# A change to a kernel

A Trainium2 kernel in raw Bass for eight cores. Each change is traced through the code before it is run; then its result is given, and at the end why.

## The inputs

From the reference program:

~~~python
kernel_name = 'mk_prb_d1_jaxref_1024_d7de15'
~~~

The reference program's inputs, by name, type and shape, before any split over the cores:

~~~text
L0_attn_x: float32 [4, 4096, 1024]
L0_attn_Wq: float32 [1024, 1024]
L0_attn_bq: float32 [1024]
L0_attn_Wk: float32 [1024, 1024]
L0_attn_bk: float32 [1024]
L0_attn_Wv: float32 [1024, 1024]
L0_attn_bv: float32 [1024]
L0_attn_Wo: float32 [1024, 1024]
L0_attn_bo: float32 [1024]
L0_attn_W1: float32 [1024, 4096]
L0_attn_b1: float32 [4096]
L0_attn_W2: float32 [4096, 1024]
L0_attn_b2: float32 [1024]
L0_attn_g1: float32 [1024]
L0_attn_beta1: float32 [1024]
L0_attn_g2: float32 [1024]
L0_attn_beta2: float32 [1024]
L0_ffn_W1: float32 [8, 1024, 4096]
L0_ffn_b1: float32 [8, 4096]
L0_ffn_W2: float32 [8, 4096, 1024]
L0_ffn_b2: float32 [8, 1024]
~~~

## The kernel

This version passes the check below. Parts that the changes do not touch are left out, as marked.

~~~python
import numpy as np
import concourse.bass as bass
import concourse.mybir as mybir
from concourse.bass_utils import run_bass_kernel_spmd
F32 = mybir.dt.float32
BF16 = mybir.dt.bfloat16
I32 = mybir.dt.int32
U32 = mybir.dt.uint32
AF = mybir.ActivationFunctionType
OP = mybir.AluOpType
AXX = mybir.AxisListType.X
D = 1024
KC = 8
NPAIR = 8
# ... lines 15 to 17 left out
NGOWN = 16
# ... lines 19 to 25 left out
KB = 1024
BIG, SMALL, NBIG, NSMALL = 512, 256, 4, 3
PAR_ROWS = NBIG * BIG + NSMALL * SMALL
SLOT_ROWS = 2 * PAR_ROWS
NSLOT = 2 * (NBIG + NSMALL)
def large(par, i):
    return par * PAR_ROWS + i * BIG, 4
def small(par, i):
    return par * PAR_ROWS + NBIG * BIG + i * SMALL, 2
SLOTS = [large(0, 0), large(0, 1), large(0, 2), small(0, 0),
# ... lines 36 to 42 left out
W_ROWS = NEXP * 16 * 128
# ... lines 44 to 63 left out
class Mem:
# ... lines 65 to 74 left out
    def dram(self):
# ... lines 76 to 89 left out
        self.bq_pp = dt("bq_pp", [128, KC])
        self.bv_pp = dt("bv_pp", [128, KC])
# ... lines 92 to 97 left out
        self.e2_c = dt("e2_c", [16, NPAIR * 128])
# ... lines 99 to 104 left out
    def sb(self, name, shape, dtype, off, end):
        per = int(np.prod(shape[1:])) * mybir.dt.size(dtype)
        assert off % 32 == 0 and off + per <= end, (name, off, per, end)
        assert self.base + off + per <= SBUF_TOP, (name, off, per)
        return self.nc.alloc_sbuf_tensor_at(name, list(shape), dtype, offset=self.base + off)
    def sbuf(self):
        sb = self.sb
        self.ring = sb("ring", [128, NU * 2048], BF16, 0, 128 * KB)
        self.wk_sb = sb("wk_sb", [128, KC * D], BF16, 0, 16 * KB)
        self.wv_sb = sb("wv_sb", [128, KC * D], BF16, 16 * KB, 32 * KB)
        self.xt = [sb(f"xt{i}", [128, D], F32, (32 + 4 * i) * KB, 56 * KB) for i in range(6)]
        self.kmax = [sb(f"kmax{i}", [128, D], F32, (56 + 4 * i) * KB, 64 * KB) for i in range(2)]
        at = (96, 100, 104, 108, 88, 92)
        self.xr = [sb(f"xr{i}", [128, D], F32, at[i] * KB, (at[i] + 4) * KB) for i in range(NXR)]
        self.row1 = sb("row1", [128, 3 * D], F32, 112 * KB, 124 * KB)
        self.lnb = [sb(f"lnb{i}", [128, D], BF16, (124 + 2 * i) * KB, 128 * KB) for i in range(2)]
        self.xntm = sb("xntm", [128, NGOWN * D], BF16, 64 * KB, 96 * KB)
        self.xo = [sb(f"xo{i}", [128, D], BF16, (96 + 2 * i) * KB, 104 * KB) for i in range(4)]
        self.xoT = [sb(f"xoT{i}", [128, D], BF16, (104 + 2 * i) * KB, 108 * KB) for i in range(2)]
        self.ktm = [sb(f"ktm{i}", [128, D], BF16, (108 + 2 * i) * KB, 112 * KB) for i in range(2)]
        self.vtm = [sb(f"vtm{i}", [128, D], BF16, (112 + 2 * i) * KB, 116 * KB) for i in range(2)]
        self.ksum = sb("ksum", [128, D], F32, 116 * KB, 120 * KB)
        self.hf = sb("hf", [128, FFC * 1024], BF16, 64 * KB, 128 * KB)
        self.q_sb = [sb(f"q_sb{i}", [128, KC * 512], BF16, (128 + 8 * i) * KB, 160 * KB)
                     for i in range(4)]
        self.he = sb("he", [128, FFC * BIG], BF16, 128 * KB, 160 * KB)
        self.rt = [sb(f"rt{i}", [128, D], F32, (128 + 4 * i) * KB, 160 * KB) for i in range(8)]
        self.wq_sb = sb("wq_sb", [128, KC * D], BF16, 160 * KB, 176 * KB)
        self.g_sb = sb("g_sb", [128, NPAIR * D], BF16, 160 * KB, 176 * KB)
# ... lines 134 to 140 stand in the diff
        self.ye = [sb(f"ye{i}", [128, 4 * 512], F32, (184 + 8 * i) * KB, 200 * KB)
                   for i in range(2)]
        self.b2s = sb("b2s", [128, D], F32, 200 * KB, 204 * KB)
        self.c_bf = [sb("c_bf0", [128, 4 * D], BF16, 160 * KB, 168 * KB),
                     sb("c_bf1", [128, 4 * D], BF16, 176 * KB, 184 * KB)]
        self.b2_row = sb("b2_row", [128, D], F32, 168 * KB, 172 * KB)
        self.g2_row = sb("g2_row", [128, D], F32, 172 * KB, 176 * KB)
        self.be2_row = sb("be2_row", [128, D], F32, 200 * KB, 204 * KB)
        at = (184, 188, 192, 196, 160, 164, 176, 180)
        self.xa = [sb(f"xa{i}", [128, D], F32, at[i] * KB, (at[i] + 4) * KB) for i in range(8)]
        r = 120 * KB
        e = 128 * KB
        self.cmp = sb("cmp", [128, 752], F32, r, e)
        self.t9 = sb("t9", [128, 144], F32, r + 3008, e)
        self.oh = sb("oh", [128, 128], BF16, r + 3584, e)
        self.rk = sb("rk", [128, 256], F32, r + 3840, e)
        self.pa = sb("pa", [128, 128], F32, r + 4864, e)
        self.pb = sb("pb", [128, 128], F32, r + 5376, e)
        self.hu = sb("hu", [128, 64], F32, r + 5888, e)
# ... lines 160 to 162 left out
        s = 192 * KB
        e = 204 * KB
        self.e2_sb = sb("e2_sb", [16, NPAIR * 128], BF16, s, e)
        self.m_sb = sb("m_sb", [128, NPAIR * 128], BF16, s + 2048, e)
# ... lines 167 to 170 left out
        self.ksbd = sb("ksbd", [128, NPAIR * 16], BF16, s + 11264, e)
        self.ones_f = sb("ones_f", [128, 128], F32, s + 11520, e)
        s = 204 * KB
# ... lines 174 to 177 left out
        self.bq_sb = sb("bq_sb", [128, KC], F32, s + 928, e)
        self.bv_sb = sb("bv_sb", [128, KC], F32, s + 960, e)
# ... lines 180 to 185 left out
        self.nmr = sb("nmr", [128, NGOWN], F32, s + 1888, e)
        self.xn01 = sb("xn01", [128, 2 * NGOWN], F32, s + 1952, e)
        self.pos = sb("pos", [128, 2 * NGOWN], I32, s + 2080, e)
# ... lines 189 to 194 left out
        self.lnv = sb("lnv", [128, 16], F32, s + 3712, e)
        self.lnr0 = sb("lnr0", [128, 16], F32, s + 3776, e)
        self.lnt = sb("lnt", [128, 16], F32, s + 3840, e)
        self.lnr = sb("lnr", [128, 16], F32, s + 3904, e)
    def sems(self):
        al = self.nc.alloc_semaphore
        self.dve_own = al("dve_own")
# ... lines 202 to 204 left out
        self.wk_in = al("wk_in")
# ... lines 206 to 214 left out
        self.xn_rdy = al("xn_rdy")
# ... lines 216 to 233 left out
        self.g_mm = al("g_mm")
# ... lines 235 to 249 left out
        self.l1_v = al("l1_v")
        self.l1_r0 = al("l1_r0")
# ... lines 252 to 256 left out
        self.c_st = [al("c_st0"), al("c_st1")]
# ... lines 258 to 284 left out
NQ = 4 * KC
NBLK = 16
# ... lines 287 to 293 left out
def ffn_unit_free(m, j):
    hb, u = divmod(j, 32)
    if u < 16:
        return m.fh_mm, hb * 64 + 4 * u + 4
    half, v = divmod(u - 16, 8)
    return m.fy_mm, hb * FFN_Y + half * 16 + 8 + v + 1
def moe_unit_in(m, s, u):
    return m.w_in[u], 16 * (s + 1)
def ffn_unit_in(m, j):
    return m.w_in[j % FFN_RING], 16 * (NSLOT + j // FFN_RING + 1)
def q_chunks(g):
    tt, i = g // 4 - 1, g % 4
    if tt < 0 or tt > 3 or i == 3:
        return []
    return [tt * KC + n for n in range(3 * i, min(3 * i + 3, KC))]
def xr_in(m, blk):
    s = blk % NXR
    return m.x_in[s], 16 * ((NG - s + NXR - 1) // NXR + blk // NXR + 1)
def xa_at(blk):
# ... lines 313 to 318 stand in the diff
    return buf.rearrange("p (k t) -> p k t", t=width)[:, :, first:first + 128]
def gpsimd_unit(m, g, bound, s, u):
    if s:
        g.wait_ge(*moe_unit_free(m, s - 1, u))
    c = s * 16 + u % 16
    g.indirect_dma_start(
        out=ring_at(m, u), out_offset=None, in_=m.ew1u if u < 16 else m.ew2u,
        in_offset=bass.IndirectOffsetOnAxis(ap=m.idx[:, c:c + 1].bitcast(U32), axis=0),
        bounds_check=bound, oob_is_err=False).then_inc(m.w_in[u], 16)
def gpsimd_ffn_unit(m, g, j):
    if j < FFN_RING:
        g.wait_ge(*moe_unit_free(m, NSLOT - 1, j))
    else:
        g.wait_ge(*ffn_unit_free(m, j - FFN_RING))
    u = j % 32
    src = m.f1u if u < 16 else m.f2u
    g.dma_start(out=ring_at(m, j % FFN_RING),
                in_=src[(u % 16) * 128:(u % 16 + 1) * 128, :]).then_inc(m.w_in[j % FFN_RING], 16)
def gpsimd_b1(m, g, s):
    if s >= 2:
        g.wait_ge(m.eh_rl, (s - 1) * FFC)
    g.indirect_dma_start(
        out=m.b1s[s % 2][:], out_offset=None, in_=m.eb1_pp,
        in_offset=bass.IndirectOffsetOnAxis(ap=m.idb[:, s:s + 1].bitcast(U32), axis=0)
    ).then_inc(m.b1_in[s % 2], 16)
def gpsimd_b2(m, g, s):
    if s:
# ... lines 346 to 351 stand in the diff
    ).then_inc(m.b2_in, 16)
def gpsimd_ksum(m, g, i):
    g.wait_ge(m.k_rdy, i + 1)
    if i == 0:
        g.tensor_copy(m.ksum[:], m.ktm[0][:]).then_inc(m.ks_acc, 1)
    else:
        g.wait_ge(m.ks_acc, i)
        g.tensor_add(m.ksum[:], m.ksum[:], m.ktm[i % 2][:]).then_inc(m.ks_acc, 1)
WQ_AT = 0
WO_AT = 20
SCATTER_AT = 22
def gpsimd_scatter(m, g, c):
    i = c % NGOWN
    g.indirect_dma_start(
        out=m.xslot,
        out_offset=bass.IndirectOffsetOnAxis(ap=m.pos[:, c:c + 1].bitcast(U32), axis=0),
        in_=m.xntm[:, i * D:(i + 1) * D], in_offset=None).then_inc(m.scat, 16)
def gpsimd_gather(m, g, blk, par):
    s, n = xa_at(blk)
    c = par * NGOWN + blk
# ... lines 372 to 382 left out
    g.tensor_add(m.xa[s][:], m.xa[s][:], m.be2_row[:]).then_inc(m.xa_b, 1)
def gpsimd_rb(m, g, blk):
    g.wait_ge(m.r_in[blk % 8], 16 * (blk // 8 + 1))
    if blk == 0:
        g.wait_ge(m.row2_in, 16 * 3)
    r = m.rt[blk % 8]
    g.tensor_add(r[:], r[:], m.b2_row[:]).then_inc(m.r_b, 1)
def gpsimd_program(m, g):
    bound = g.to_reg(W_ROWS - 1)
    g.dma_start(out=m.ident[:], in_=m.ident_c).then_inc(m.id_in, 16)
    for src, dst, sem in ((m.wk, m.wk_sb, m.wk_in), (m.wv, m.wv_sb, m.wv_in)):
        for k in range(KC):
            g.dma_start(out=dst[:, k * D:(k + 1) * D],
                        in_=src[k * 128:(k + 1) * 128, :]).then_inc(sem, 16)
        if src is m.wk:
            g.dma_start(out=m.bk_sb[:], in_=m.bk_row).then_inc(m.wk_in, 16)
            g.dma_start(out=m.onesrow[:], in_=m.ones_c[0:1, :]).then_inc(m.wk_in, 16)
    g.dma_start(out=m.e2_sb[:], in_=m.e2_c).then_inc(m.rk_in, 16)
    g.dma_start(out=m.tri[:], in_=m.tri_c).then_inc(m.rk_in, 16)
# ... lines 402 to 409 stand in the diff
            k = i - WO_AT
            g.wait_ge(m.q_mm, NQ)
            g.wait_ge(m.v_mm, NGOWN)
            g.dma_start(out=m.wo_sb[:, k * D:(k + 1) * D],
                        in_=m.wo[k * 128:(k + 1) * 128, :]).then_inc(m.wo_in, 16)
        if i == SCATTER_AT:
            g.wait_ge(m.pos_rdy, 1)
            g.wait_ge(m.zfill, 16 * 11)
        if SCATTER_AT <= i < SCATTER_AT + 8:
            for j in range(4):
                gpsimd_scatter(m, g, 4 * (i - SCATTER_AT) + j)
    g.wait_ge(m.v_mm, NG)
    for u in range(8):
        gpsimd_unit(m, g, bound, 0, u)
    g.wait_ge(m.row1_in, 16)
    g.wait_ge(m.m_rdy, 1)
    for blk in range(NBLK):
# ... lines 427 to 436 stand in the diff
    for k in range(NXR):
        g.wait_ge(m.l1_st[k], 16 * ((NBLK - k + NXR - 1) // NXR))
    for u in range(22, 31):
# ... lines 440 to 450 stand in the diff
    for hb in range(2):
        for u in range(32):
            j = hb * 32 + u + FFN_RING
            if j < N_FFN_U:
                gpsimd_ffn_unit(m, g, j)
            if u < 8:
                gpsimd_rb(m, g, hb * 8 + u)
            if 8 <= u < 12:
                gpsimd_gather(m, g, hb * 8 + u - 8, 0)
                if u > 8:
                    gpsimd_gather(m, g, hb * 8 + u - 9, 1)
                if u > 9:
                    gpsimd_xb(m, g, hb * 8 + u - 10)
        gpsimd_gather(m, g, hb * 8 + 3, 1)
        gpsimd_xb(m, g, hb * 8 + 2)
        gpsimd_xb(m, g, hb * 8 + 3)
        for b in range(4, 8):
            gpsimd_gather(m, g, hb * 8 + b, 0)
# ... lines 469 to 472 left out
        gpsimd_xb(m, g, hb * 8 + 7)
def sync_x(m, y, g):
    s = g % 6
    if g >= 6:
        y.wait_ge(m.xn_rdy, g - 5)
    y.dma_start(out=m.xt[s][:], in_=m.xs[g * 128:(g + 1) * 128, :]).then_inc(m.x_in[s], 16)
def sync_slot_x(m, y, s):
    row, nb = SLOTS[s]
    if s >= 1:
        y.wait_ge(m.xsl_tr, blocks_before(s))
    y.dma_start(out=m.xsl[:, 0:nb * D].rearrange("p (b d) -> p b d", d=D),
                in_=m.xslot[row:row + nb * 128, :].rearrange("(b p) d -> p b d", p=128)
                ).then_inc(m.xsl_in, 16)
def sync_program(m, y):
    sync_x(m, y, 0)
    sync_x(m, y, 1)
    y.dma_start(out=m.cv[:], in_=m.cv_c).then_inc(m.sp_c, 16)
    y.dma_start(out=m.bq_sb[:], in_=m.bq_pp).then_inc(m.sp_c, 16)
# ... lines 491 to 498 stand in the diff
            y.wait_ge(m.zt_rdy, 1)
            y.dma_start(out=m.xslot[i * 512:(i + 1) * 512, :]
                        .rearrange("(b p) d -> p b d", p=128),
                        in_=m.zt[:].unsqueeze(1).to_broadcast([128, 4, D])
                        ).then_inc(m.zfill, 16)
    y.wait_ge(m.kv_mm, NG)
    y.wait_ge(m.ks_acc, NG)
    y.wait_ge(m.xn_tr, NG)
    y.wait_ge(m.scat, 16 * 2 * NGOWN)
    for blk in range(4):
        sync_xr(m, y, blk)
    y.wait_ge(m.m_rdy, 1)
    y.dma_start(out=m.row1[:], in_=m.rows1).then_inc(m.row1_in, 16)
    sync_xr(m, y, 4)
# ... lines 513 to 529 stand in the diff
            y.wait_ge(m.eh_mm, (NSLOT - 1) * FFC)
            y.wait_ge(m.xsl_tr, blocks_before(NSLOT))
            sync_c(m, y, 0)
        row, nb = SLOTS[s]
        for half in range(2):
            y.wait_ge(m.ey_cp, 2 * s + half + 1)
            y.dma_start(out=m.yslot[row:row + nb * 128, half * 512:(half + 1) * 512]
                        .rearrange("(b p) d -> p b d", p=128),
                        in_=m.ye[half][:, 0:nb * 512].rearrange("p (b d) -> p b d", d=512)
                        ).then_inc(m.ye_st[half], 16)
    y.dma_start(out=m.b2_row[:], in_=m.rows2[:, 0:D]).then_inc(m.row2_in, 16)
    y.dma_start(out=m.g2_row[:], in_=m.rows2[:, D:2 * D]).then_inc(m.row2_in, 16)
    y.dma_start(out=m.be2_row[:], in_=m.rows2[:, 2 * D:3 * D]).then_inc(m.row2_in, 16)
    for blk in range(8):
        y.dma_start(out=m.rt[blk][:],
                    in_=m.x1d[blk * 128:(blk + 1) * 128, :]).then_inc(m.r_in[blk], 16)
    for half in range(2):
        y.wait_ge(m.ye_st[half], 16 * NSLOT)
    for blk in range(4):
# ... lines 549 to 551 left out
    for blk in range(4, 12):
# ... lines 553 to 560 left out
    for blk in range(12, NBLK):
        sync_xa(m, y, blk)
    for blk in range(8, NBLK):
# ... lines 564 to 577 left out
def sync_cT_store(m, y, i):
    y.wait_ge(m.l1_T, i + 1)
    tt, b = divmod(i, 4)
    y.dma_start(out=m.cT[tt * 128:(tt + 1) * 128, b * D:(b + 1) * D],
                in_=m.cst[i % 2][:]).then_inc(m.c_st[i % 2], 16)
# ... lines 583 to 594 left out
def xn_lhs(m, k, g):
    if g < NGOWN:
# ... lines 597 to 599 left out
def tensor_xn_T(m, t, bk, g):
    src = m.xntm[:, g * D:(g + 1) * D] if g < NGOWN else m.xo[g % 4][:]
    t.wait_ge(m.xn_rdy, g + 1)
    bk.claim(t, 4)
    for k in range(KC):
        ins = t.transpose(m.psb[4][:, k * 128:(k + 1) * 128], src[:, k * 128:(k + 1) * 128],
                          m.ident[:])
    ins.then_inc(m.xn_tr, 1)
    bk.emptied(4, m.xT_rdy, g + 1)
def tensor_q(m, t, bk, i):
    tt, n = divmod(i, KC)
    if i == 0:
        t.wait_ge(m.wq_in, 16 * KC)
    bk.claim(t, 7)
    for k in range(KC):
        ins = t.matmul(m.ps[7][:], m.wq_sb[:, k * D + n * 128:k * D + (n + 1) * 128],
                       m.xnT[tt % 2][:, k * 512:(k + 1) * 512],
                       start=(k == 0), stop=(k == KC - 1))
    ins.then_inc(m.q_mm, 1)
    bk.emptied(7, m.q_exp, i + 1)
def tensor_kv(m, t, g):
    t.wait_ge(m.k_rdy, g + 1)
    t.wait_ge(m.v_cp, g + 1)
    for p in range(NPAIR):
        sl = slice(p * 128, (p + 1) * 128)
        ins = t.matmul(m.ps[5 + p // 4][:, (p % 4) * 128:(p % 4 + 1) * 128],
# ... lines 626 to 632 stand in the diff
    t.wait_ge(m.zt_rdy, 1)
    for b in (5, 6):
        t.matmul(ps[b][:], m.zt[:, 0:128], m.zt[:, 0:512], start=True, stop=False)
    tensor_xn_T(m, t, bk, 0)
    for g in range(NG):
        if g + 1 < NG:
            tensor_xn_T(m, t, bk, g + 1)
        t.wait_ge(m.xT_rdy, g + 1)
        if g == 0:
            t.wait_ge(m.wk_in, 16 * (KC + 2))
        for hh in range(2):
            bk.claim(t, hh)
        for k in range(KC):
            for hh in range(2):
                t.matmul(ps[hh][:], xn_lhs(m, k, g),
                         m.wk_sb[:, k * D + hh * 512:k * D + (hh + 1) * 512],
                         start=(k == 0), stop=False)
        for hh in range(2):
            ins = t.matmul(ps[hh][:], m.onesrow[:], m.bk_sb[0:1, hh * 512:(hh + 1) * 512],
# ... lines 652 to 657 left out
        if g == 0:
            t.wait_ge(m.wv_in, 16 * KC)
        for hh in range(2):
            bk.claim(t, 2 + hh)
        for k in range(KC):
            for hh in range(2):
                ins = t.matmul(ps[2 + hh][:], xn_lhs(m, k, g),
                               m.wv_sb[:, k * D + hh * 512:k * D + (hh + 1) * 512],
                               start=(k == 0), stop=(k == KC - 1))
# ... lines 667 to 675 left out
        if g == RANK_AT:
# ... lines 677 to 685 left out
def tensor_ksum(m, t, bk):
# ... lines 687 to 695 left out
    for p in range(NPAIR):
# ... lines 697 to 702 left out
def tensor_g(m, t, bk):
    t.wait_ge(m.wo_in, 16 * KC)
    for i in range(2 * NPAIR):
# ... lines 706 to 708 left out
        t.matmul(m.ps[b][:], m.m_sb[:, p * 128:(p + 1) * 128],
                 m.wo_sb[:, p * D + hh * 512:p * D + (hh + 1) * 512],
                 start=True, stop=True).then_inc(m.g_mm, 1)
        bk.emptied(b, m.g_cpa if hh else m.g_cp, p + 1)
def tensor_den(m, t, bk, tt):
# ... lines 714 to 718 left out
    for p in range(NPAIR):
        ins = t.matmul(m.ps[b][0:16, :], m.ksbd[:, p * 16:(p + 1) * 16],
                       m.q_sb[tt][:, p * 512:(p + 1) * 512], start=(p == 0), stop=(p == NPAIR - 1))
    ins.then_inc(m.den_mm, 1)
    bk.emptied(b, m.den_inv, tt + 1)
def tensor_zb(m, t, bk, i):
    tt, p = divmod(i, NPAIR)
# ... lines 726 to 731 left out
def tensor_attn(m, t, bk, i):
    tt, blk = divmod(i, 4)
    q = m.q_sb[tt]
    t.wait_ge(m.qz, (tt + 1) * NPAIR)
    if i == 0:
        t.wait_ge(m.g_cp, NPAIR)
        t.wait_ge(m.g_cpa, NPAIR)
    pb = 4 + 2 * (i % 2)
    for hh in range(2):
        bk.claim(t, pb + hh)
        for p in range(NPAIR):
            ins = t.matmul(m.ps[pb + hh][:], q[:, p * 512 + blk * 128:p * 512 + (blk + 1) * 128],
                           m.g_sb[:, p * D + hh * 512:p * D + (hh + 1) * 512],
                           start=(p == 0), stop=(p == NPAIR - 1))
        bk.emptied(pb + hh, m.l1_add, i + 1)
    ins.then_inc(m.at_mm, 1)
def tensor_l1_T(m, t, bk, i):
    b = 2 + i % 2
    t.wait_ge(m.l1_bf, i + 1)
    bk.claim(t, b)
    for k in range(KC):
        ins = t.transpose(m.psb[b][:, k * 128:(k + 1) * 128],
                          m.lnb[i % 2][:, k * 128:(k + 1) * 128], m.ident[:])
    ins.then_inc(m.l1_tr, 1)
    bk.emptied(b, m.l1_T, i + 1)
def tensor_attention(m, t, bk):
    for tt in range(4):
        tensor_den(m, t, bk, tt)
    tensor_g(m, t, bk)
    for i in range(NPAIR):
        tensor_zb(m, t, bk, i)
    for i in range(NBLK):
        tensor_attn(m, t, bk, i)
# ... lines 765 to 772 stand in the diff
    bk.claim(t, b)
    for k in range(KC):
        ins = t.transpose(m.psb[b][:, k * 128:(k + 1) * 128],
                          m.xsl[:, blk * D + k * 128:blk * D + (k + 1) * 128], m.ident[:])
    ins.then_inc(m.xsl_tr, 1)
    bk.emptied(b, m.xsl_T, blocks_before(s) + blk + 1)
def tensor_expert(m, t, bk, s):
# ... lines 780 to 786 stand in the diff
    t.wait_ge(m.xsl_T, blocks_before(s + 1))
    for n in range(FFC):
        u = n // 2
        if n % 2 == 0:
            t.wait_ge(*moe_unit_in(m, s, u))
        b = hset[n % 4]
        bk.claim(t, b)
        wt = ring_at(m, u)
        for k in range(KC):
            o = (n % 2) * 1024 + k * 128
            ins = t.matmul(ps[b][:, 0:w], wt[:, o:o + 128], xT[:, k * BIG:k * BIG + w],
# ... lines 798 to 805 stand in the diff
            u = 16 + half * 8 + v
            t.wait_ge(*moe_unit_in(m, s, u))
            wt = ring_at(m, u)
            for cc in range(4):
                c = 4 * v + cc
                if half == 0 and v == 0:
                    t.wait_ge(m.eh_rl, s * FFC + c + 1)
                elif half == 0 and cc == 0:
                    t.wait_ge(m.eh_rl, s * FFC + c + 4)
                for blk in range(nb):
                    if c == 0:
                        bk.claim(t, yset[blk])
                    ins = t.matmul(ps[yset[blk]][:],
                                   m.he[:, c * BIG + blk * 128:c * BIG + (blk + 1) * 128],
                                   wt[:, cc * 512:(cc + 1) * 512],
                                   start=(c == 0), stop=(c == FFC - 1))
            ins.then_inc(m.ey_mm, 1)
            if half == 0 and s + 1 < NSLOT and v >= 3 and v - 3 < SLOTS[s + 1][1]:
                tensor_slot_T(m, t, bk, s + 1, v - 3, hset[v - 3])
        for blk in range(nb):
            bk.emptied(yset[blk], m.ey_cp, 2 * s + half + 1)
def tensor_ffn(m, t, bk):
    ps = m.ps
    for hb in range(2):
        t.wait_ge(m.c_in, 16 * 2 * (hb + 1))
        for n in range(FFC):
# ... lines 832 to 835 left out
            for sub in range(2):
                b = 4 + (2 * n + sub) % 4
                bk.claim(t, b)
                for k in range(KC):
                    o = (n % 2) * 1024 + k * 128
                    c = m.c_bf[sub].rearrange("p (b k t) -> p b k t", k=KC, t=128)[:, :, k, :]
                    ins = t.matmul(ps[b][:], wt[:, o:o + 128], c,
                                   start=(k == 0), stop=(k == KC - 1))
# ... lines 844 to 850 left out
                    if quad == 0:
                        t.wait_ge(*ffn_unit_in(m, j))
                    wt = ring_at(m, j % FFN_RING)
                    for cc in range(4):
                        c = 4 * v + cc
                        if half == 0 and quad == 0:
                            t.wait_ge(m.fh_rl, hb * 64 + 2 * c + 2)
                        for blk in range(4):
                            if c == 0:
                                bk.claim(t, ys[blk])
                            o = c * 1024 + quad * 512 + blk * 128
                            ins = t.matmul(ps[ys[blk]][:], m.hf[:, o:o + 128],
                                           wt[:, cc * 512:(cc + 1) * 512],
                                           start=(c == 0), stop=(c == FFC - 1))
                    ins.then_inc(m.fy_mm, 1)
                for blk in range(4):
                    bk.emptied(ys[blk], m.fy_add, hb * 16 + half * 8 + quad * 4 + blk + 1)
def tensor_program(m, t):
    bk = Banks()
# ... lines 870 to 877 stand in the diff
def vector_stats(m, v, own, b):
    for j in range(2):
        g = 2 * b + j
        s = g % 6
        v.wait_ge(m.x_in[s], 16 * (g // 6 + 1))
        for hh in range(2):
            ins = v.bn_stats(m.bst[:, (2 * j + hh) * 6:(2 * j + hh + 1) * 6],
                             m.xt[s][:, hh * 512:(hh + 1) * 512])
    own.mark(ins)
    own.settle(v)
    for j in range(2):
        g = 2 * b + j
        ins = v.bn_aggr(m.mv[:, 2 * g:2 * g + 2], m.bst[:, 12 * j:12 * j + 12])
    own.mark(ins)
    own.settle(v)
    var = m.mv[:, 4 * b:4 * b + 4].rearrange("p (g two) -> p g two", two=2)[:, :, 1]
    v.tensor_scalar(m.ve[:, 2 * b:2 * b + 2], var, EPS_LN, None, op0=OP.add).then_inc(m.st_v, 1)
def vector_norm(m, v, own, b):
    sl = slice(2 * b, 2 * b + 2)
# ... lines 897 to 905 left out
    for g in (2 * b, 2 * b + 1):
# ... lines 907 to 909 left out
        if g < NGOWN:
            dst = m.xntm[:, g * D:(g + 1) * D]
            v.tensor_scalar(m.xn01[:, 2 * g:2 * g + 2], xt[:, 0:2], mean, rs,
                            op0=OP.subtract, op1=OP.mult)
            v.tensor_scalar(m.nmr[:, g:g + 1], mean, -1.0, rs, op0=OP.mult, op1=OP.mult)
        else:
            dst = m.xo[g % 4][:]
            if g >= NGOWN + 4:
                v.wait_ge(m.xn_tr, g - 3)
        v.tensor_scalar(dst, xt[:], mean, rs, op0=OP.subtract, op1=OP.mult).then_inc(m.xn_rdy, 1)
def bc(ap, shape, axis):
    return ap.unsqueeze(axis).to_broadcast(shape)
def vector_route(m, v, own, piece):
    cv = m.cv
    ge = OP.is_ge
    u = m.hu[:, 0:16]
    t1 = m.hu[:, 16:32]
    t2 = m.hu[:, 32:48]
    gr = m.gr
# ... lines 929 to 934 stand in the diff
        c47 = m.cmp[:].rearrange("p (a b) -> p a b", b=47)
        k47 = bc(cv[:, CV_K47:CV_K47 + 47], [128, 16, 47], 1)
        own.mark(v.tensor_tensor(c47, bc(u, [128, 16, 47], 2), k47, op=ge))
        own.settle(v)
        own.mark(v.tensor_reduce(out=t1, in_=c47, op=OP.add, axis=AXX))
        own.settle(v)
        own.mark(v.tensor_scalar(u, u, -1.0, None, op0=OP.mult))
        own.settle(v)
        own.mark(v.tensor_tensor(c47, bc(u, [128, 16, 47], 2), k47, op=ge))
        own.settle(v)
        own.mark(v.tensor_reduce(out=t2, in_=c47, op=OP.add, axis=AXX))
        own.settle(v)
    elif piece == 1:
        own.mark(v.scalar_tensor_tensor(u, t1, 48.0, t2, op0=OP.add, op1=OP.subtract))
        own.settle(v)
        c11 = m.cmp[:, 0:176].rearrange("p (a b) -> p a b", b=11)
        own.mark(v.tensor_tensor(c11, bc(u, [128, 16, 11], 2),
                                 bc(cv[:, CV_K8:CV_K8 + 11], [128, 16, 11], 1), op=ge))
        own.settle(v)
        own.mark(v.tensor_reduce(out=t1, in_=c11, op=OP.add, axis=AXX))
# ... lines 955 to 992 left out
        own.mark(v.tensor_reduce(out=q, in_=c8, op=OP.add, axis=AXX))
# ... lines 994 to 997 left out
        own.mark(v.tensor_reduce(out=b0, in_=c4, op=OP.add, axis=AXX))
# ... lines 999 to 1002 left out
        own.mark(v.tensor_reduce(out=o4, in_=v3(o), op=OP.add, axis=AXX))
        own.settle(v)
        own.mark(v.tensor_scalar(o4, o4, 4.0, None, op0=OP.is_equal))
# ... lines 1006 to 1011 left out
        own.mark(v.tensor_scalar(b0, b0, 4.0, None, op0=OP.min))
# ... lines 1013 to 1023 left out
        own.mark(v.tensor_scalar(si, sn, 0.0, None, op0=OP.max))
# ... lines 1025 to 1030 left out
    elif piece == 4:
        bp, bn, sp = gr[:, 32:40], gr[:, 40:48], gr[:, 64:72]
        lim, first, small = gr[:, 80:88], gr[:, 88:96], gr[:, 96:104]
        v.tensor_scalar(lim, bn, float(BIG), None, op0=OP.mult)
        v.tensor_scalar(first, bp, float(BIG), None, op0=OP.mult)
        own.mark(v.tensor_scalar(small, sp, float(SMALL), float(NBIG * BIG),
# ... lines 1037 to 1047 left out
        own.mark(v.tensor_tensor(p3, rk3, bc(lim, sh, 2), op=ge))
        own.settle(v)
        own.mark(v.tensor_tensor(p3, p3, bc(small, sh, 2), op=OP.mult))
        own.settle(v)
        own.mark(v.tensor_tensor(p3, p3, rk3, op=OP.add))
        own.settle(v)
        own.mark(v.tensor_tensor(p3, p3, bc(first, sh, 2), op=OP.add))
# ... lines 1055 to 1059 left out
        own.mark(v.tensor_reduce(out=pf, in_=pr, op=OP.add, axis=AXX))
# ... lines 1061 to 1063 left out
    else:
# ... lines 1065 to 1082 left out
        own.mark(v.tensor_reduce(out=es, in_=cs, op=OP.add, axis=AXX))
# ... lines 1084 to 1098 left out
        own.mark(v.tensor_scalar(e, e, 2.0, None, op0=OP.mult))
        own.settle(v)
        own.mark(v.tensor_scalar(e4[:, 1], e4[:, 1], 1.0, None, op0=OP.add))
        own.settle(v)
        own.mark(v.tensor_scalar(e3[:, 1], e3[:, 1], 1.0, None, op0=OP.add))
        own.settle(v)
        v.tensor_copy(m.ide[:], e)
        ei = gr[:, 118:132]
        own.mark(v.tensor_scalar(ei, e, 128.0, cv[:, CV_P:CV_P + 1], op0=OP.mult, op1=OP.add))
        own.settle(v)
        v.tensor_copy(m.idb[:], ei)
        ew, eq = gr[:, 132:146], gr[:, 146:159]
        own.mark(v.tensor_tensor(eq, e[:, 1:14], e[:, 0:13], op=OP.is_equal))
        own.settle(v)
        own.mark(v.tensor_scalar(eq, eq, NO_COPY, None, op0=OP.mult))
        own.settle(v)
        own.mark(v.tensor_scalar(ew, e, 2048.0, None, op0=OP.mult))
        own.settle(v)
        own.mark(v.tensor_add(ew[:, 1:14], ew[:, 1:14], eq))
        own.settle(v)
        ix = m.cmp[:, 64:288].rearrange("p (s u) -> p s u", u=16)
        own.mark(v.tensor_tensor(ix, bc(ew, [128, NSLOT, 16], 2),
# ... lines 1121 to 1127 stand in the diff
    own.mark(v.memset(m.ksbd[:], 0.0))
    vector_stats(m, v, own, 0)
    vector_norm(m, v, own, 0)
    vector_stats(m, v, own, 1)
    vector_norm(m, v, own, 1)
    for g in range(NG):
        b = g // 2 + 2
        if b < NG // 2:
            if g % 2 == 0:
                vector_stats(m, v, own, b)
            else:
                vector_norm(m, v, own, b)
        km = m.kmax[g % 2]
        k = m.ktm[g % 2]
        if g == RANK_AT + 1:
            vector_route(m, v, own, 2)
        v.wait_ge(m.k_mm, g + 1)
        for hh in range(2):
            v.tensor_scalar(km[:, hh * 512:(hh + 1) * 512], m.ps[hh][:], 0.0, None,
# ... lines 1147 to 1150 left out
        if g in ROUTE:
            vector_route(m, v, own, ROUTE[g])
# ... lines 1153 to 1160 left out
def vector_kv(m, v):
# ... lines 1162 to 1165 left out
    for p in range(NPAIR):
# ... lines 1167 to 1176 left out
def vector_q(m, v, i):
    n = i % KC
# ... lines 1179 to 1184 left out
def vector_q_elu(m, v, i):
    tt, n = divmod(i, KC)
# ... lines 1187 to 1191 left out
def vector_qz(m, v, i):
    tt, p = divmod(i, NPAIR)
# ... lines 1194 to 1198 left out
def vector_ln_stats(m, v, own, x, i, sem):
# ... lines 1200 to 1205 left out
    v.tensor_scalar(m.lnv[:, i:i + 1], m.lnm[:, 2 * i + 1:2 * i + 2], EPS_LN, None,
                    op0=OP.add).then_inc(sem, 1)
def vector_ln_rstd(m, v, own, i):
    r0, t, ve, r = (x[:, i:i + 1] for x in (m.lnr0, m.lnt, m.lnv, m.lnr))
# ... lines 1210 to 1217 left out
def vector_l1_first(m, v, own, i):
# ... lines 1219 to 1227 left out
    vector_ln_stats(m, v, own, x1, i, m.l1_v)
def vector_l1_second(m, v, own, i):
    x1 = m.xr[i % NXR]
    v.wait_ge(m.l1_r0, i + 1)
    vector_ln_rstd(m, v, own, i)
    own.mark(v.scalar_tensor_tensor(x1[:], x1[:], m.lnm[:, 2 * i:2 * i + 1], m.row1[:, D:2 * D],
                                    op0=OP.subtract, op1=OP.mult))
    own.settle(v)
    v.scalar_tensor_tensor(x1[:], x1[:], m.lnr[:, i:i + 1], m.row1[:, 2 * D:3 * D],
                           op0=OP.mult, op1=OP.add).then_inc(m.l1_out, 1)
def vector_attention(m, v, own):
    vector_kv(m, v)
    for p in range(NPAIR):
        v.wait_ge(m.g_mm, 2 * p + 1)
        v.tensor_copy(m.g_sb[:, p * D:p * D + 512], m.ps[4 + 2 * p % 4][:]).then_inc(m.g_cp, 1)
    for i in range(NPAIR):
        vector_qz(m, v, i)
    v.wait_ge(m.row1_in, 16)
    for i in range(NBLK):
        vector_l1_first(m, v, own, i)
# ... lines 1248 to 1262 stand in the diff
    hi = s % 2
    hset = [4 * hi + i for i in range(4)]
    oset = [4 * (1 - hi) + i for i in range(4)]
    b2 = m.b2s
# ... lines 1267 to 1273 stand in the diff
        v.wait_ge(m.ey_mm, s * MOE_Y + half * 8 + 8)
        if s:
            v.wait_ge(m.ye_st[half], 16 * s)
        elif half == 0:
            for k in range(2):
                v.wait_ge(m.c_st[k], 16 * NBLK // 2)
        for blk in range(nb):
            ins = v.scalar_tensor_tensor(m.ye[half][:, blk * 512:(blk + 1) * 512],
                                         m.ps[yset[blk]][:], 0.5,
                                         b2[:, half * 512:(half + 1) * 512],
                                         op0=OP.mult, op1=OP.add)
        ins.then_inc(m.ey_cp, 1)
def vector_l2_first(m, v, own, blk):
    v.wait_ge(m.fy_add, (blk // 8) * 16 + 8 + blk % 8 + 1)
    vector_ln_stats(m, v, own, m.rt[blk % 8], blk, m.l2_v)
def vector_l2_second(m, v, own, blk):
    r = m.rt[blk % 8]
    v.wait_ge(m.l2_r0, blk + 1)
    vector_ln_rstd(m, v, own, blk)
# ... lines 1293 to 1296 left out
    v.scalar_tensor_tensor(r[:], r[:], m.lnr[:, blk:blk + 1], m.xa[xa_at(blk)[0]][:],
                           op0=OP.mult, op1=OP.add).then_inc(m.o_rdy, 1)
def vector_ffn(m, v, own):
    for hb in range(2):
        for half in range(2):
            for quad in range(2):
                v.wait_ge(m.fy_mm, hb * FFN_Y + half * 16 + quad * 8 + 8)
                for b in range(4):
                    blk = hb * 8 + quad * 4 + b
                    r = m.rt[blk % 8][:, half * 512:(half + 1) * 512]
                    v.wait_ge(m.r_b, blk + 1)
                    v.tensor_add(r, r, m.ps[4 * quad + b][:]).then_inc(m.fy_add, 1)
                if half:
                    for b in range(4):
                        blk = hb * 8 + quad * 4 + b
                        vector_l2_first(m, v, own, blk)
                    for b in range(4):
                        vector_l2_second(m, v, own, hb * 8 + quad * 4 + b)
def vector_program(m, v):
# ... lines 1316 to 1322 stand in the diff
def scalar_rsqrt(a, own, r0, ve, sem):
    own.mark(a.activation(r0, ve, AF.Ln))
    own.settle(a)
    a.activation(r0, r0, AF.Exp, scale=-0.5).then_inc(sem, 1)
def scalar_stat(m, a, own, b):
    a.wait_ge(m.st_v, b + 1)
    scalar_rsqrt(a, own, m.r0[:, 2 * b:2 * b + 2], m.ve[:, 2 * b:2 * b + 2], m.st_r0)
def scalar_xT(m, a, g):
    src = m.psb[4][:].rearrange("p (k t) -> p k t", t=128)
    a.wait_ge(m.xn_tr, g + 1)
    if g < NGOWN:
        tt = g // 4
        dst = by_feature(m.xnT[tt % 2], 512, g % 4 * 128)
        if tt >= 2:
            a.wait_ge(m.q_mm, (tt - 1) * KC)
    else:
        dst = by_feature(m.xoT[g % 2], 128, 0)
        if g >= NGOWN + 2:
            a.wait_ge(m.v_mm, g - 1)
# ... lines 1342 to 1368 left out
def scalar_q(m, a, i):
    tt, n = divmod(i, KC)
# ... lines 1371 to 1376 left out
    own.mark(a.activation(ps, ps, AF.Ln, bias=m.cv[0:16, CV_E:CV_E + 1]))
# ... lines 1378 to 1385 left out
def scalar_l1_T(m, a, i):
    b = 2 + i % 2
    a.wait_ge(m.l1_tr, i + 1)
    if i >= 2:
        a.wait_ge(m.c_st[i % 2], 16 * (i // 2))
    a.copy(m.cst[i % 2][:], m.psb[b][:]).then_inc(m.l1_T, 1)
def scalar_l1_bf(m, a, i):
    a.wait_ge(m.l1_out, i + 1)
    if i >= 2:
        a.wait_ge(m.l1_tr, i - 1)
    a.copy(m.lnb[i % 2][:], m.xr[i % NXR][:]).then_inc(m.l1_bf, 1)
def scalar_attention(m, a, own):
    a.wait_ge(m.ks_mm, 1)
    a.wait_ge(m.k_rdy, NG)
    a.copy(m.kmax[0][:, 0:512], m.ps[2][:])
    a.copy(m.kmax[0][:, 512:1024], m.ps[3][:]).then_inc(m.ks_cp, 1)
    for tt in range(4):
        scalar_den(m, a, own, tt)
    for p in range(NPAIR):
        a.wait_ge(m.g_mm, 2 * p + 2)
# ... lines 1406 to 1422 stand in the diff
    a.wait_ge(m.b1_in[s % 2], 16 * (s // 2 + 1))
    if s == 0:
        a.wait_ge(m.at_mm, NBLK)
# ... lines 1426 to 1436 stand in the diff
        if hb == 0:
            a.wait_ge(m.ey_cp, 2 * NSLOT)
            a.wait_ge(m.ey_mm, NSLOT * MOE_Y)
        else:
            a.wait_ge(m.fy_mm, FFN_Y)
        for n in range(FFC):
            for sub in range(2):
                i = 2 * n + sub
                a.wait_ge(m.fh_mm, hb * 64 + i + 1)
                a.activation(m.hf[:, n * 1024 + sub * 512:n * 1024 + (sub + 1) * 512],
                             m.ps[4 + i % 4][:], AF.Relu,
                             bias=m.b1_sb[:, n:n + 1]).then_inc(m.fh_rl, 1)
        for b in range(8):
            blk = hb * 8 + b
            a.wait_ge(m.l2_v, blk + 1)
            scalar_rsqrt(a, own, m.lnr0[:, blk:blk + 1], m.lnv[:, blk:blk + 1], m.l2_r0)
def scalar_program(m, a):
    own = Own(m.act_own)
# ... lines 1455 to 1461 stand in the diff
    with m.nc.Block() as block:
        @block.tensor
        def _(t):
            tensor_program(m, t)
        @block.vector
        def _(v):
            vector_program(m, v)
        @block.scalar
        def _(a):
            scalar_program(m, a)
        @block.gpsimd
        def _(g):
            gpsimd_program(m, g)
        @block.sync
        def _(y):
            sync_program(m, y)
    return m.nc
def pp(vec):
    return np.ascontiguousarray(vec.reshape(-1, 128).T)
# ... lines 1481 to 1496 left out
def pair_rows():
    e2 = np.zeros((16, NPAIR * 128), np.float32)
    for p in range(NPAIR):
# ... lines 1500 to 1532 left out
        own = x[seq, half * TOWN:(half + 1) * TOWN]
# ... lines 1534 to 1547 left out
~~~

## The check

Each version is built for the chip and then run in the instruction-level simulator with its race detector on. The run must end, and the outputs must be finite and agree with the reference within bounds. A version can fail by a data race, a semaphore race, a deadlock, NaN or inf, wrong values, a read of memory that it has not written, or a refusal by the build. The simulator fills memory that was never written with NaN and refuses most reads of bytes that still belong to an earlier tile.

## Change 1, to the kernel above

~~~diff
--- before.py
+++ after.py
@@ -134,7 +134,9 @@
         self.xnT = [sb(f"xnT{i}", [128, KC * 512], BF16, (176 + 8 * i) * KB, 192 * KB)
                     for i in range(2)]
         self.wo_sb = sb("wo_sb", [128, KC * D], BF16, 176 * KB, 192 * KB)
-        self.cst = [sb(f"cst{i}", [128, D], BF16, (184 + 2 * i) * KB, 188 * KB) for i in range(2)]
+        self.cst = [sb("cst0", [128, D], BF16, 194 * KB, 196 * KB),
+                    sb("cst1", [128, D], BF16, 200 * KB, 202 * KB)]
+        self.xT0 = sb("xT0", [128, KC * BIG], BF16, 184 * KB, 192 * KB)
         self.xT = [sb(f"xT{i}", [128, KC * BIG], BF16, (160 + 8 * i) * KB, 176 * KB)
                    for i in range(2)]
         self.xsl = sb("xsl", [128, 4 * D], BF16, 176 * KB, 184 * KB)
@@ -313,6 +315,8 @@
     return (blk % 4, blk // 4 + 1) if blk < 12 else (4 + blk % 4, 1)
 def blocks_before(s):
     return sum(x[1] for x in SLOTS[:s])
+def slot_xT(m, s):
+    return m.xT[s % 2] if s else m.xT0
 def ring_at(m, pos):
     return m.ring[:, pos * 2048:(pos + 1) * 2048]
 def by_feature(buf, width, first):
@@ -346,6 +350,7 @@
         g.wait_ge(m.ey_cp, 2 * s)
     else:
         g.wait_ge(m.qz, NQ)
+        g.wait_ge(m.c_st[1], 16 * NBLK // 2)
     g.indirect_dma_start(
         out=m.b2s[:], out_offset=None, in_=m.eb2,
         in_offset=bass.IndirectOffsetOnAxis(ap=m.ide[:, s:s + 1].bitcast(U32), axis=0)
@@ -402,8 +407,8 @@
     g.dma_start(out=m.ones_bf[:], in_=m.ones_c).then_inc(m.rk_in, 16)
     for i in range(NG):
         gpsimd_ksum(m, g, i)
-        if WQ_AT <= i < WQ_AT + 4:
-            for k in range(2 * (i - WQ_AT), 2 * (i - WQ_AT) + 2):
+        if WQ_AT <= i < WQ_AT + 2:
+            for k in range(4 * (i - WQ_AT), 4 * (i - WQ_AT) + 4):
                 g.dma_start(out=m.wq_sb[:, k * D:(k + 1) * D],
                             in_=m.wq[k * 128:(k + 1) * 128, :]).then_inc(m.wq_in, 16)
         if WO_AT <= i < WO_AT + KC:
@@ -427,10 +432,12 @@
         g.wait_ge(m.xr_n, blk + 1)
         x = m.xr[blk % NXR]
         g.tensor_add(x[:], x[:], m.row1[:, 0:D]).then_inc(m.xr_b, 1)
-        if blk == 2:
+        if 4 <= blk < 12:
+            gpsimd_unit(m, g, bound, 0, blk + 4)
+        if blk == 12:
             g.wait_ge(m.scat, 16 * 2 * NGOWN)
-        if 2 <= blk < 9:
-            for u in range(8 + 2 * (blk - 2), 10 + 2 * (blk - 2)):
+        if 12 <= blk < 15:
+            for u in range(16 + 2 * (blk - 12), 18 + 2 * (blk - 12)):
                 gpsimd_unit(m, g, bound, 0, u)
     gpsimd_b1(m, g, 0)
     g.wait_ge(m.l1_bf, NBLK)
@@ -440,11 +447,12 @@
         gpsimd_unit(m, g, bound, 0, u)
     g.wait_ge(m.l1_tr, NBLK)
     gpsimd_unit(m, g, bound, 0, 31)
-    gpsimd_b2(m, g, 0)
     for s in range(1, NSLOT):
         gpsimd_b1(m, g, s)
         for u in range(NU):
             gpsimd_unit(m, g, bound, s, u)
+            if s == 1 and u == 10:
+                gpsimd_b2(m, g, 0)
         gpsimd_b2(m, g, s)
     for j in range(FFN_RING):
         gpsimd_ffn_unit(m, g, j)
@@ -491,8 +499,9 @@
     y.dma_start(out=m.bv_sb[:], in_=m.bv_pp).then_inc(m.sp_c, 16)
     y.dma_start(out=m.b1_sb[:], in_=m.b1_pp).then_inc(m.sp_c, 16)
     y.dma_start(out=m.ones_f[:], in_=m.ones_c).then_inc(m.sp_c, 16)
-    y.wait_ge(m.wk_in, 16 * (KC + 2))
     for g in range(2, NG):
+        if g == 4:
+            y.wait_ge(m.wk_in, 16 * (KC + 2))
         sync_x(m, y, g)
         if 12 <= g < 23:
             i = g - 12
@@ -513,17 +522,19 @@
     sync_xr(m, y, 5)
     for blk in range(NBLK):
         sync_x1_store(m, y, blk)
-        if blk >= 2:
-            sync_cT_store(m, y, blk - 2)
         if blk >= 1 and blk - 1 + NXR < NBLK:
             sync_xr(m, y, blk - 1 + NXR)
-    sync_slot_x(m, y, 0)
+        if blk == 3:
+            y.wait_ge(m.g_mm, 2 * NPAIR)
+            sync_slot_x(m, y, 0)
+        if blk >= 3:
+            sync_cT_store(m, y, blk - 3)
     for s in range(NSLOT):
         if s + 1 < NSLOT:
             sync_slot_x(m, y, s + 1)
         if s == 0:
-            sync_cT_store(m, y, NBLK - 2)
-            sync_cT_store(m, y, NBLK - 1)
+            for i in range(NBLK - 3, NBLK):
+                sync_cT_store(m, y, i)
         if s == NSLOT - 1:
             for k in range(2):
                 y.wait_ge(m.c_st[k], 16 * NBLK // 2)
@@ -626,7 +637,8 @@
                        m.vtm[g % 2][:, sl], m.ktm[g % 2][:, sl],
                        start=False, stop=(g == NG - 1 and p % 4 == 3))
     ins.then_inc(m.kv_mm, 1)
-RANK_AT = 16
+RANK_AT = 15
+LATE_T = {5: 12, 10: 13, 14: 14, 18: 15}
 def tensor_phase_a(m, t, bk):
     ps = m.ps
     t.wait_ge(m.id_in, 16)
@@ -765,8 +777,11 @@
         if i < 12:
             tensor_zb(m, t, bk, NPAIR + 2 * i)
             tensor_zb(m, t, bk, NPAIR + 2 * i + 1)
-        if i >= 2:
-            tensor_l1_T(m, t, bk, i - 2)
+        if 3 <= i < 15:
+            tensor_l1_T(m, t, bk, i - 3)
+        if i in (12, 13):
+            for blk in (2 * (i - 12), 2 * (i - 12) + 1):
+                tensor_slot_T(m, t, bk, 0, blk, blk % 2)
 def tensor_slot_T(m, t, bk, s, blk, b):
     if blk == 0:
         t.wait_ge(m.xsl_in, 16 * (s + 1))
@@ -780,7 +795,7 @@
     ps = m.ps
     nb = SLOTS[s][1]
     w = nb * 128
-    xT = m.xT[s % 2]
+    xT = slot_xT(m, s)
     hi = s % 2
     hset = [4 * hi + i for i in range(4)]
     oset = [4 * (1 - hi) + i for i in range(4)]
@@ -798,8 +813,8 @@
                            start=(k == 0), stop=(k == KC - 1))
         ins.then_inc(m.eh_mm, 1)
         bk.emptied(b, m.eh_rl, s * FFC + n + 1)
-        if s == 0 and n in (7, 15):
-            tensor_l1_T(m, t, bk, NBLK - 2 + n // 8)
+        if s == 0 and n in LATE_T:
+            tensor_l1_T(m, t, bk, LATE_T[n])
     for half in range(2):
         yset = oset if half == 0 else hset
         for v in range(8):
@@ -870,8 +885,6 @@
     tensor_phase_a(m, t, bk)
     tensor_ksum(m, t, bk)
     tensor_attention(m, t, bk)
-    for blk in range(SLOTS[0][1]):
-        tensor_slot_T(m, t, bk, 0, blk, 4 + blk)
     for s in range(NSLOT):
         tensor_expert(m, t, bk, s)
     tensor_ffn(m, t, bk)
@@ -929,6 +942,7 @@
     v3 = lambda x: x.rearrange("p (a b) -> p a b", b=4)
     if piece == 0:
         v.wait_ge(m.sp_c, 16 * N_SP_C)
+        v.wait_ge(m.xn_rdy, NGOWN)
         x2 = m.xn01[:].rearrange("p (g two) -> p g two", two=2)
         own.mark(v.tensor_add(u, x2[:, :, 0], x2[:, :, 1]))
         own.settle(v)
@@ -1121,7 +1135,7 @@
                                  bc(cv[:, CV_UB:CV_UB + 16], [128, NSLOT, 16], 1), op=OP.add))
         own.settle(v)
         v.tensor_copy(m.idx[:], m.cmp[:, 64:288]).then_inc(m.pos_rdy, 1)
-ROUTE = {13: 0, 14: 1, 18: 3, 19: 4, 20: 5}
+ROUTE = {11: 0, 15: 1, 19: 3, 20: 4, 21: 5}
 def vector_phase_a(m, v, own):
     v.memset(m.zt[:], 0.0).then_inc(m.zt_rdy, 1)
     v.memset(m.m_sb[:], 0.0)
@@ -1248,15 +1262,17 @@
         if i < 12:
             vector_qz(m, v, NPAIR + 2 * i)
             vector_qz(m, v, NPAIR + 2 * i + 1)
+        if i in (12, 13):
+            vector_slot_T(m, v, 0, (2 * (i - 12), 2 * (i - 12) + 1))
         if i:
             vector_l1_second(m, v, own, i - 1)
     vector_l1_second(m, v, own, NBLK - 1)
-def vector_slot_T(m, v, s):
+def vector_slot_T(m, v, s, blocks):
     hi = (s - 1) % 2
-    for blk in range(SLOTS[s][1]):
-        b = 4 * hi + blk
+    for blk in blocks:
+        b = blk % 2 if s == 0 else 4 * hi + blk
         v.wait_ge(m.xsl_tr, blocks_before(s) + blk + 1)
-        v.tensor_copy(by_feature(m.xT[s % 2], BIG, blk * 128),
+        v.tensor_copy(by_feature(slot_xT(m, s), BIG, blk * 128),
                       m.psb[b][:].rearrange("p (k t) -> p k t", t=128)).then_inc(m.xsl_T, 1)
 def vector_expert(m, v, own, s):
     nb = SLOTS[s][1]
@@ -1267,7 +1283,7 @@
     v.wait_ge(m.b2_in, 16 * (s + 1))
     own.mark(v.tensor_scalar(b2[:], b2[:], 0.5, None, op0=OP.mult))
     if s + 1 < NSLOT:
-        vector_slot_T(m, v, s + 1)
+        vector_slot_T(m, v, s + 1, range(SLOTS[s + 1][1]))
     own.settle(v)
     for half in range(2):
         yset = oset if half == 0 else hset
@@ -1316,7 +1332,6 @@
     own = Own(m.dve_own)
     vector_phase_a(m, v, own)
     vector_attention(m, v, own)
-    vector_slot_T(m, v, 0)
     for s in range(NSLOT):
         vector_expert(m, v, own, s)
     vector_ffn(m, v, own)
@@ -1406,17 +1421,27 @@
         a.copy(m.g_sb[:, p * D + 512:(p + 1) * D], m.ps[5 + 2 * p % 4][:]).then_inc(m.g_cpa, 1)
         if p in (3, 5, 7):
             scalar_xr(m, a, p // 2 - 1)
-    for i in range(NBLK):
-        a.wait_ge(m.l1_v, i + 1)
-        scalar_rsqrt(a, own, m.lnr0[:, i:i + 1], m.lnv[:, i:i + 1], m.l1_r0)
+    for i in range(13):
+        scalar_l1_root(m, a, own, i)
         if i + 3 < NBLK:
             scalar_xr(m, a, i + 3)
         if i:
             scalar_l1_bf(m, a, i - 1)
-        if i >= 2:
-            scalar_l1_T(m, a, i - 2)
-    scalar_l1_bf(m, a, NBLK - 1)
-def scalar_expert(m, a, s):
+        if i >= 3:
+            scalar_l1_T(m, a, i - 3)
+    scalar_l1_T(m, a, 10)
+    scalar_l1_T(m, a, 11)
+def scalar_l1_root(m, a, own, i):
+    a.wait_ge(m.l1_v, i + 1)
+    scalar_rsqrt(a, own, m.lnr0[:, i:i + 1], m.lnv[:, i:i + 1], m.l1_r0)
+def scalar_l1_late(m, a, own, n):
+    if n in (0, 6, 10):
+        scalar_l1_root(m, a, own, {0: 13, 6: 14, 10: 15}[n])
+    if n in (3, 8, 12, 15):
+        scalar_l1_bf(m, a, {3: 12, 8: 13, 12: 14, 15: 15}[n])
+    if n - 1 in LATE_T:
+        scalar_l1_T(m, a, LATE_T[n - 1])
+def scalar_expert(m, a, own, s):
     nb = SLOTS[s][1]
     w = nb * 128
     hset = [4 * (s % 2) + i for i in range(4)]
@@ -1426,11 +1451,11 @@
     else:
         a.wait_ge(m.ey_mm, s * MOE_Y)
     for n in range(FFC):
+        if s == 0:
+            scalar_l1_late(m, a, own, n)
         a.wait_ge(m.eh_mm, s * FFC + n + 1)
         a.activation(m.he[:, n * BIG:n * BIG + w], m.ps[hset[n % 4]][:, 0:w], AF.Relu,
                      bias=m.b1s[s % 2][:, n:n + 1]).then_inc(m.eh_rl, 1)
-        if s == 0 and n in (7, 15):
-            scalar_l1_T(m, a, NBLK - 2 + n // 8)
 def scalar_ffn(m, a, own):
     a.wait_ge(m.sp_c, 16 * N_SP_C)
     for hb in range(2):
@@ -1455,7 +1480,7 @@
     scalar_phase_a(m, a, own)
     scalar_attention(m, a, own)
     for s in range(NSLOT):
-        scalar_expert(m, a, s)
+        scalar_expert(m, a, own, s)
     scalar_ffn(m, a, own)
 def build():
     m = Mem()
~~~

### Trace

1. The hunks in order.
 - SBUF: `cst0` moves to 194–196 KB and `cst1` to 200–202 KB. New `xT0` takes 184–192 KB.
 - `slot_xT` gives `xT0` for s=0.
 - `gpsimd_b2(0)` gains a wait on `c_st[1]` at 128.
 - `wq` loads go in two trips of four.
 - Slot-0 units 8–15 go to blk 4–11, units 16–21 to blk 12–14.
 - b2 of slot 0 moves to s=1, u=10.
 - Sync: the `wk_in` wait moves to g=4, `sync_slot_x(0)` to blk 3, and cT stores lag by 3.
 - PE: `RANK_AT` 15; l1 transposes lag by 3, with 12–15 inside expert 0; slot-0 transposes at i=12, 13 in banks 0, 1.
 - DVE: `ROUTE` and slot copies move, with a new `xn_rdy` wait. ACT: roots 13–15, bf 12–15 and T 12–15 move into expert 0.

2. `cst0`: who else holds 194–196 KB? With s = 192 KB, `m_sb` is at s+2048, 2048 bytes, exactly 194–196 KB. Its printed reader is `tensor_g`. The first `cst0` write is `scalar_l1_T(0)` after `l1_tr` ≥ 1, and that transpose is issued after all of `tensor_g`; the Trainium skill's TensorE page says matmuls complete in program order. `e2_sb` (192–194 KB) is untouched. `ye[1]` (192–200 KB) is next; DVE at s=0, half 0 waits both `c_st` at 128 before either half is written. Closed.

3. `cst1` at s+8192: the tenants between s+4096 and s+11264 are on omitted lines. `tensor_zb` still runs to i=11 while `cst1` is first written near i=4, so an operand of zb there would matter; the deciding lines are left out. `b2s` (200–204 KB) is printed: its load now waits `c_st[1]` ≥ 16*16//2 = 128, i.e. all eight odd stores landed. That covers the overlap.

4. `xT0` at 184–192 KB overlays `xnT[1]` and upper `wo_sb`. Its writer, DVE `vector_slot_T(0)`, waits `xsl_tr`, whose transposes follow `tensor_g` on PE, and wo loading waited `q_mm` at NQ. `ye[0]` overwrites it only after `ey_mm` ≥ 8, past all up-matmuls of expert 0. Slot 1 then uses `xT[1]` (168–176 KB, over `g_sb`); its transposes follow every attn on PE.

5. `xsl` at 176–184 KB overlays lower `wo_sb`. Sync waits `g_mm` ≥ 16 first. Scatter completion was waited earlier by sync (`scat`, 16*32), so `xslot` is written.

6. PSUM for slot 0. Blocks 0–3 use banks 0, 1, 0, 1, each through `claim`. DVE reads `blk % 2`, which matches. Block 2 at PE i=13 needs `xsl_T` ≥ 1, made by DVE at i=12 from block 0. Expert 0 waits `xsl_T` ≥ 4. DVE places the copies at i=12 and 13, after first(i), when PE has issued them. No circle.

7. Does the late l1 chain deadlock? ACT's loop ends at i=12: root 12, bf 11, T 9, then T 10 and 11. T(11) needs `c_st[1]` ≥ 80, i.e. cT store 9, at sync blk 12, behind `sync_x1_store(12)` and `l1_out` 13; DVE second(12) needs root 12, done. PE's T(11) at i=14 needs `l1_bf` 12, done.

8. Expert 0 on ACT waits `at_mm` 16. PE attn 15 claims the banks of attn 13, freed by DVE first(13), which needs no later root. Then n=0 root 13; n=3 bf 12 (`l1_out` 13); PE after n=5 transposes 12 into bank 2, whose last user n=2 is emptied by `eh_rl` 3. ACT at n=6 does root 14, then T(12) needing `c_st[0]` ≥ 96, store 10 at sync blk 13, behind `l1_out` 14, enabled by root 13. PE n=6 claims bank 2 behind `l1_T` 13. Consistent.

9. Rest of the chain: n=8 bf 13; PE n=10 T 13; ACT n=10 root 15, n=11 T(13) needs store 11 at blk 14, behind `l1_out` 15, from root 14. n=12 bf 14; PE n=14 T 14; ACT n=15 does bf 15 (`l1_out` 16, from root 15) and T(14), needing store 12 at blk 15. PE n=18 T 15; ACT n=19 needs `c_st[1]` ≥ 112, store 13, after `sync_slot_x(1)`, which needs only `xsl_tr` 4. All earlier events.

10. GpSimd: does its order starve expert 0? Units 8–15 are issued by blk 11 and `gpsimd_b1(0)` precedes the `l1_bf` 16 wait. That wait is met at ACT n=15; the up phase needs only units 0–15. Unit 31 waits `l1_tr` 16, from PE n=18. At s=1, u=10, `gpsimd_unit` waits slot 0's unit 10 being consumed (about `eh_mm` 22), past all late transposes. Then `gpsimd_b2(0)` waits `c_st[1]`, which depends on ACT n=19. DVE's `b2_in` 16 follows; DVE has finished its attention part, so nothing earlier waits on it.

11. Ring overlays: units 16–21 are 64–88 KB, in `xntm`, guarded by the `scat` wait at blk 12. Units 8–15 (32–64 KB) cover `xt` and `kmax`, after `v_mm` NG and `m_rdy`, later than before. Units 28–31 keep their `l1_bf` and `l1_tr` waits.

12. Routing: piece 0 at g=11 needs blocks 0–15 in `xn01`. At g=11, b=7, `vector_norm` writes 14 and 15 just before, and `v.wait_ge(m.xn_rdy, NGOWN)` settles it. Piece 1 at g=15; PE rank at g=15 comes after its k-matmuls, so DVE's `k_mm` 16 wait is met before PE reaches rank. Piece 2 at g=16 precedes `k_mm` 17. `pos_rdy` now comes at g=21; gpsimd waits at i=22, behind `k_rdy` 23. The rank body is left out, but the printed order has no cycle.

13. `wq`: trips 0, 1 give chunks 0–7, eight increments, matching `wq_in` 16*KC. Moving `wk_in` to g=4 only lets loads into fresh `xt` slots 2, 3 go earlier.

14. No printed access is left unordered and every late wait has an earlier producer. The riskiest new access is `cst1` over an omitted tenant near 200 KB; its visible overlap with `b2s` is closed by the `c_st[1]` wait, and `cst0` over `m_sb` by PE order. The forecast is a pass, with a race at 200 KB as the remaining doubt.

Verdict before the run: it passes the check (chance of passing: 79 in 100).

### Result

The version passed the check.

## Why change 1 passed

A near version failed with a data race:

~~~text
RaceCondition: Single-core race (core 0)
READ(xn01_147) without proper synchronization with prior op WRITE(xn01_147) which is DVE instruction #199, but this READ is only synchronized with DVE instructions through #198.
Prior Instruction I-13660 : DVE TensorScalarPtr out=[dt.float32@xn01_147_set+28:[[32, 128], [1, 2]]] in=[dt.float32@xt2_48_set:[[1024, 128], [1, 2]], dt.float32@mv_141_set+28:[[64, 128], [1, 1]], dt.float32@rstd_145_set+14:[[32, 128], [1, 1]]] op0=AluOpType.subtract reverse0=False op1=AluOpType.mult reverse1=False apply_transpose=False is_tensor_scalar_addr=False is_scalar_tensor_tensor=False is_tensor_tensor_scan=False negate_second_output=False 
[cut]
~~~

From that version to this one:

~~~diff
--- before.py
+++ after.py
@@ -943,4 +943,5 @@
     if piece == 0:
         v.wait_ge(m.sp_c, 16 * N_SP_C)
+        v.wait_ge(m.xn_rdy, NGOWN)
         x2 = m.xn01[:].rearrange("p (g two) -> p g two", two=2)
         own.mark(v.tensor_add(u, x2[:, :, 0], x2[:, :, 1]))
~~~

What needed the new wait was the move of route piece 0 from g=13 to g=11 in `ROUTE`. At g=11, `b = g // 2 + 2` is 7, so `vector_norm` writes `xn01` for blocks 14 and 15 in the same trip. Piece 0 then reads all of `xn01` in `v.tensor_add(u, x2[:, :, 0], x2[:, :, 1])`.

Those `xn01` writes carry no printed increment or mark. The `dst` write that follows in each block does `.then_inc(m.xn_rdy, 1)`, so the sixteenth count comes from block 15, after its `xn01` write. The new `v.wait_ge(m.xn_rdy, NGOWN)` therefore covers both blocks.

The near version differs only by that line. Its message names the pair: a read of `xn01` ordered through DVE instruction #198, and a write, #199, at `xn01` +28 with `mv` +28 and `rstd` +14. That is block 14.

In the kernel before the change, piece 0 ran at g=13. `vector_stats(8)` at g=12 came between, and its `own.mark` and `own.settle` likely ordered the earlier writes; the body of `Own` is not printed.

The rule comes from the message, whose printed part names a DVE write, and from the code, where piece 0 reads on the same engine: a same-engine read needs synchronization with the prior write. The Vector engine page agrees that DRAIN does not make a read-after-write safe, though one intervening DVE op removed staleness in its measured cases. The effect of the near version on a chip is not run.

The trace in hindsight. The forecast was right. Step 12 decided it: g=11 gives b=7, blocks 14 and 15 are written just before, and the wait on `xn_rdy` at 16 covers them. No conclusion of a step is false, but two details are. Step 1 says that T 12–15 move into expert 0 on ACT, while the removed lines show T 14 and 15 already there. Step 6 says that PE has issued the slot transposes when DVE reaches the copies; on PE they come after attn and `tensor_l1_T`, and it is `v.wait_ge(m.xsl_tr, ...)` that orders the copies. Step 14 ranked `cst1` as the riskiest access, while the near run places the demonstrated race at `xn01`. Step 3 rested on left-out tenants around 200 KB, step 7 on the left-out body of `sync_x1_store`, and step 10 on the left-out `moe_unit_free` for "about `eh_mm` 22". The pass settles the doubt in steps 3 and 14 about a race at `cst1` in the simulator only.

To carry over. When a routing step on VectorE moves to an earlier trip, check which writes of its input now fall in the same trip and which printed wait, on an increment after the last of them, still orders the read.
